# A change to a kernel

A Trainium2 kernel in raw Bass. Each change is traced through the code before it is run; then its result is given, and at the end why.

## The inputs

The reference program's inputs, by name, type and shape:

~~~text
x: float32 [50000, 160]
src: int32 [25000]
dst: int32 [25000]
edge_attr_10: float32 [25000, 10]
edge_attr_16: float32 [25000, 16]
edge_attr_4: float32 [25000, 4]
edge_attr_8: float32 [25000, 8]
node_vec1: float32 [50000, 1]
node_vec1_n2: float32 [50000, 1]
node_vec1_n3: float32 [50000, 1]
L0_gnn_W_sc_s: float32 [64, 64]
L0_gnn_W_sc_v: float32 [32, 32]
L0_gnn_W1_s: float32 [64, 64]
L0_gnn_W1_v: float32 [32, 32]
L0_gnn_W2_s: float32 [96, 64]
L0_gnn_W2_v: float32 [96, 32]
L0_gnn_W3: float32 [96, 1]
L0_gnn_fcW1: float32 [8, 64]
L0_gnn_fcW2: float32 [64, 192]
L1_gnn_W_si0: float32 [64, 64]
L1_gnn_W_si1: float32 [32, 32]
L1_gnn_W_l1_0: float32 [64, 64]
L1_gnn_W_l1_1: float32 [32, 32]
L1_gnn_W_l2_00: float32 [64, 64]
L1_gnn_W_l2_10: float32 [32, 64]
L1_gnn_W_l2_01: float32 [64, 32]
L1_gnn_W_l2_11: float32 [32, 32]
L1_gnn_W_fc1: float32 [10, 100]
L1_gnn_W_fc2: float32 [100, 192]
L2_gnn_Wfc1: float32 [16, 64]
L2_gnn_Wfc2: float32 [64, 192]
L2_gnn_Wsc0: float32 [64, 64]
L2_gnn_Wsc1: float32 [32, 32]
L2_gnn_Wl1_0: float32 [64, 64]
L2_gnn_Wl1_1: float32 [32, 32]
L2_gnn_Wl2_s: float32 [96, 64]
L2_gnn_Wl2_v: float32 [96, 32]
L2_gnn_Wa: float32 [96, 1]
L3_gnn_Ws_sc_a: float32 [64, 64]
L3_gnn_Wv_sc_a: float32 [32, 32]
L3_gnn_Ws_sc_c: float32 [64, 64]
L3_gnn_Wv_sc_c: float32 [32, 32]
L3_gnn_Ws_l1_a: float32 [64, 64]
L3_gnn_Wv_l1_a: float32 [32, 32]
L3_gnn_Ws_l1_c: float32 [64, 64]
L3_gnn_Wv_l1_c: float32 [32, 32]
L3_gnn_W_fc1: float32 [10, 100]
L3_gnn_W_fc2: float32 [100, 192]
L3_gnn_Ws_l2_a: float32 [96, 96]
L3_gnn_Wv_l2_a: float32 [96, 96]
L3_gnn_Ws_l2_c: float32 [96, 96]
L3_gnn_Wv_l2_c: float32 [96, 96]
L3_gnn_Ws_l3: float32 [96, 64]
L3_gnn_Wv_l3: float32 [96, 32]
~~~

## The kernel

This version passes the check below. Parts that the changes do not touch are left out, as marked.

~~~python
import numpy as np
import concourse.bass as bass
from concourse import mybir
from contextlib import ExitStack
N_NODES, N_EDGES = 50000, 25000
S, V = 64, 32
F = S + 3 * V
XW = F + 4
CH = 128
P = 128
BT = 4
NBLK = 100
NP = NBLK * BT * P
NPAIR = 98
NT = 2 * NPAIR
EP = NT * P
EA = 38
RING = 8
TRING = 4
SQRT_LAG = [2, 2, 2, 3]
APPLY_LAG = [4, 3, 3, 4]
STORE_LAG = [5, 4, 4, 5]
A_LEAD = [5, 2, 2, 2]
QUAD = 4
NRING = 8
X_EARLY = 4
OUT_LAG = 7
XGR = 4
AW = 2 + F
AW3 = 2 * F
MW = 24
MF = 96
MC = 4 * MF
# ... lines 34 to 36 left out
XC = 4 + 2 * F + 4 + 2 * 30
EA_AT = 2 * F + 8
W1C = 2 * F
SCC = BT * F + S
FAR = 262144.0
R3 = float(1.0 / np.sqrt(3.0))
C_S, C_X = float(np.sin(np.pi / 8.0)), float(np.cos(np.pi / 8.0))
EPS = 1e-5
SORT_COLS = 784
ZN, ZRUNS = 2592, 25
Z_FIRST, Z_OPEN, Z_PER_PAIR = 9, 4, 3
TWO_PI_HI = 6.28125
TWO_PI_LO = float(2 * np.pi - 6.28125)
GUESS = float(0x5f3759df)
ROUND = 12582912.0
r = lambda n: float(1.0 / np.sqrt(float(n)))
LAYERS = [
# ... lines 54 to 62 left out
NAMES = [
# ... lines 64 to 74 left out
PACKED = [L["hid"] == 64 for L in LAYERS]
FC1C = [P if PACKED[l] else 2 * P for l in range(4)]
FC2C = [384 if PACKED[l] else 192 for l in range(4)]
WAT, WCOLS = [], 0
for l, L in enumerate(LAYERS):
    at = {}
    for key, width in (('fc1', FC1C[l]), ('fc2', FC2C[l]), ('w1', W1C * L["groups"])):
        at[key] = WCOLS
# ... lines 83 to 85 left out
SC_ALL = sum(SCC * m["groups"] for m in LAYERS)
L2_AT, W2_AT, SMALL = 0, 480, 480 + 3 * W2C
V_BLOCKS = [(0, MF, 0, 32), (1, 0, 32, MF), (2, 64, 0, 64), (3, 0, 64, MF), (4, 32, 0, MF)]
# ... lines 89 to 93 left out
        n, at, G = NAMES[l], WAT[l], L["groups"]
# ... lines 95 to 128 left out
def back(k, turn, lag, ring=RING):
    return (k - lag) % ring, turn + (k - lag) // ring
def steps(eng, first, last, steady, body, ring=RING):
    lo, hi = steady
    for q in range(first, lo):
        body(q, q % ring, q // ring)
    with eng.Fori(0, (hi - lo) // ring) as i:
        for k in range(ring):
            body(i * ring + (lo + k), k, i + lo // ring)
    for q in range(hi, last):
        body(q, q % ring, q // ring)
def within(q, lo, hi):
    return lo <= q < hi if isinstance(q, int) else True
def wait(eng, sem, value):
    if isinstance(value, int) and value <= 0:
        return
    eng.wait_ge(sem, value)
def alone(eng, passed):
    eng.sem_inc(passed, 1)
def build(nc, nodes, front, back_rows, gate_rows, pairs, first4, eattr, main, small, self_rows, mark_rows, out):
    f32, i32, bf16 = mybir.dt.float32, mybir.dt.int32, mybir.dt.bfloat16
    ALU, ACT, AX = mybir.AluOpType, mybir.ActivationFunctionType, mybir.AxisListType
    ctx = ExitStack()
    with ctx:
        def sb(name, shape, dt=f32):
            return ctx.enter_context(nc.sbuf_tensor(name, shape, dt))
        def sem(name):
            return ctx.enter_context(nc.semaphore(name))
        def sems(name, n):
            return [sem(f"{name}{i}") for i in range(n)]
        xtab = [nodes] + [nc.dram_tensor(f"x_after_{l}", (NP, F), f32, kind="Internal").ap() for l in range(3)]
        agg = nc.dram_tensor("aggregates", (NP, AW), f32, kind="Internal").ap()
        rec_pairs = nc.dram_tensor("sorted_pairs", (EP, 2), i32, kind="Internal").ap()
        rec_attr = nc.dram_tensor("sorted_attr", (EP, EA), f32, kind="Internal").ap()
        rec_first4 = nc.dram_tensor("sorted_first4", (EP, 4), f32, kind="Internal").ap()
        flag_row = nc.dram_tensor("run_flags", (1, EP), bf16, kind="Internal").ap()
        dst_row0 = nc.dram_tensor("given_dst", (1, EP), f32, kind="Internal").ap()
        wide = sb("wide", [P, EP])
        flags_all = wide[:, 0:EP // 2].bitcast(bf16)
        meta_all = sb("meta_all", [P, NPAIR, MW])
        dst_index = sb("dst_index", [P, NPAIR, 2], i32)
        index_ring = sb("index_ring", [P, XGR, 2], i32)
        mark_ring = sb("mark_ring", [P, XGR, 2, 4])
        dst_marks = sb("dst_marks", [P, NPAIR, 2, 4])
        dst_count = sb("dst_count", [P, NPAIR, 2])
        ident = sb("ident", [P, P])
        ones = sb("ones", [P, 1])
# ... lines 176 to 178 left out
        gate_all = sb("gate_all", [P, NBLK * BT * 3])
# ... lines 180 to 185 left out
        meta = sb("meta", [P, RING, MW])
        xg = sb("xg", [P, XGR, XC])
# ... lines 188 to 192 left out
        arena = sb("arena", [P, NRING * BT * (F + AW)])
# ... lines 194 to 198 left out
        tot = arena[:, o4:o4 + TRING * 2 * (2 + AW3)].rearrange("p (r t c) -> p r t c", r=TRING, t=2)
# ... lines 200 to 206 left out
        attr = sb("attr", [P, NRING, BT, 3])
# ... lines 208 to 213 left out
        gates = sb("gates", [P, NRING, BT, 2])
# ... lines 215 to 217 left out
        def part(a, n, rows=NPAIR):
            return arena[0:rows, a:a + n]
# ... lines 220 to 230 left out
        dst1 = part(3028, 256)
# ... lines 232 to 237 left out
        later1 = part(7020, 256)
# ... lines 239 to 246 left out
        sort_attr = arena[:, 6952:6952 + EA]
        attr_rows = wide[0:NPAIR, EP // 2:EP // 2 + 256 * 4]
        blank = arena[:, 7424:7424 + ZN]
        raw = nT[:, :, :].rearrange("p b c -> p (b c)")[:, 0:SMALL]
        count_last, count_whole, count_past = (part(6720 + NPAIR * n, NPAIR, 1) for n in range(3))
        L2_STRIP = P + 3 * MF
        l2_rows = arena[:, 5364:5364 + 2 * L2_STRIP]
        two_banks = [ctx.enter_context(nc.psum_tensor(f"bank{i}", [P, 1024], f32)) for i in range(4)]
        bank = [two_banks[i // 2][:, (i % 2) * 512:(i % 2) * 512 + 512] for i in range(8)]
        passed_any = sem("passed")
        passed = {e: passed_any for e in ("sp", "gp", "pe", "dve", "act")}
# ... lines 258 to 275 left out
        CHAIN_FLAGS = 9
        counts_ready, counts_turned = sem("counts_ready"), sem("counts_turned")
        blank_ready = sem("blank_ready")
        zeroed = sems("zeroed", Z_OPEN)
        marks_kept = sem("marks_kept")
        marks_in, index_ready, count_chain, dst_ready = sems("marks_in", XGR), sem("index_ready"), sem("count_chain"), sem("dst_ready")
        extra_gated, tot_summed = sem("extra_gated"), sem("tot_summed")
        meta_in, ea_in = sems("meta_in", RING), sems("ea_in", XGR)
        gathered, spread = sems("gathered", RING), sems("spread", RING)
        turned, turned_out = sem("turned"), sem("turned_out")
        h_ready, h_act, f_ready, w_ready = sem("h_ready"), sem("h_act"), sem("f_ready"), sem("w_ready")
        y_ready, wy_ready, dprod_ready, msg_ready = sem("y_ready"), sem("wy_ready"), sem("dprod_ready"), sem("msg_ready")
        fa_out, f_summed, f_free = sem("fa_out"), sem("f_summed"), sem("f_free")
        msg_turned, scanned = sem("msg_turned"), sem("scanned")
        tot_ready, tot_out = sems("tot_ready", 2), sems("tot_out", 2)
        half_done = sem("half_done")
        TRIG_OPS, ROOT_OPS = 7, 12
        x_in, a_in, stored = sems("x_in", NRING), sems("a_in", NRING), sems("stored", NRING)
        nturned, nturned_out, sc_ready = sem("nturned"), sem("nturned_out"), sem("sc_ready")
        abs_ready, first_added, attr_copied = sem("abs_ready"), sem("first_added"), sem("attr_copied")
# ... lines 296 to 303 left out
        slot_uses = [len(range(k, NPAIR, RING)) for k in range(RING)]
        EDGE_STEADY = (RING, 96)
        FIRST_STEADY = (2 * RING, 96)
        NODE_STEADY = (NRING, 96)
        LOADS_STEADY = (NRING, 88)
        def edge_count(l, q):
            return q + (l * NPAIR + 1)
        def slot_count(l, k, turn):
            return turn + (l * slot_uses[k] + 1)
        def given_count(l, k, turn):
            return turn * (RING // XGR) + (k // XGR + l * len(range(k % XGR, NPAIR, XGR)) + 1)
        def node_count(l, b):
            return b + (l * NBLK + 1)
        node_uses = [len(range(k, NBLK, NRING)) for k in range(NRING)]
        def node_slot(l, k, turn):
            return turn + (l * node_uses[k] + 1)
        def bank_of(G, k, j):
            if G == 2:
                return bank[4 + j], 0
            return (bank[4 + 2 * (k % 2)], j * F) if j < 3 else (bank[5 + 2 * (k % 2)], 0)
# ... lines 324 to 327 left out
        def _(sp):
# ... lines 329 to 341 left out
            def bring_flags(c, landed):
                sp.dma_start(flags_all[:, c * piece:(c + 1) * piece], flag_row[:, c * piece:(c + 1) * piece].to_broadcast([P, piece]))\
                    .then_inc(landed, 16)
            bring_flags(0, flags_in_first)
            for l in range(4):
                L = LAYERS[l]
                def edge_loads(q, k, turn):
                    if within(q, 0, NPAIR):
                        pair = q if isinstance(q, int) else sp.snap(q)
                        ea = rec_attr.rearrange("(q t p) c -> p q t c", t=2, p=P)
                        if l or within(q, RING, NPAIR):
                            wait(sp, spread[k], slot_count(l, k, turn - 1) * 32)
                        alone(sp, passed["sp"])
                        sp.dma_start(meta[:, k, :], meta_all[:, bass.ds(pair, 1), :]
                                     .rearrange("p o c -> p (o c)")).then_inc(meta_in[k], 16)
                        wait(sp, turned, edge_count(l, q - XGR))
                        alone(sp, passed["sp"])
                        sp.dma_start(xg[:, k % XGR, EA_AT:XC].rearrange("p (t c) -> p t c", t=2)[:, :, 0:L["rad"]],
# ... lines 360 to 377 left out
                def row_load(b, k):
                    at = b if isinstance(b, int) else sp.snap(b)
                    sp.dma_start(xn[:, place(k)], xrows[bass.ds(at, 1)].rearrange("o p c -> (o p) c")).then_inc(x_in[k], 16)
                for k in range(NRING if l else 0):
                    sp.wait_ge(stored[k], 16 * l * node_uses[k])
                if l == 0:
                    for n in range(Z_OPEN):
                        sp.wait_ge(zeroed[n], 16 * len(range(n, ZRUNS, Z_OPEN)))
                for k in range(X_EARLY):
                    row_load(k, k)
                for k in range(RING):
                    sp.wait_ge(spread[k], 32 * slot_uses[k] * (l + 1))
                def aggregate_load(b, k):
                    at = b if isinstance(b, int) else sp.snap(b)
                    if l in (0, 3):
                        wait(sp, x_added, b + ({0: 1, 3: NBLK + 1}[l] - NRING) if not isinstance(b, int) or b >= NRING else 0)
                    elif not isinstance(b, int) or b >= NRING:
                        wait(sp, sc_ready, 2 * (b + (l * NBLK + 1 - NRING)))
                    alone(sp, passed["sp"])
                    sp.dma_start(an[:, k].rearrange("p t c -> p (t c)"),
                                 arows[bass.ds(at, 1)].rearrange("o p c -> (o p) c")).then_inc(a_in[k], 16)
                def node_loads(b, k, turn):
                    if isinstance(b, int) and b == 0:
# ... lines 401 to 422 left out
        def _(gp):
# ... lines 424 to 454 left out
            gp.engine_nop().then_inc(records_ready, 1)
            gp.wait_ge(meta_ready, 1)
            for l in range(4):
                def edge_moves(q, k, turn):
                    if within(q, 0, NPAIR):
                        gp.wait_ge(meta_in[k], slot_count(l, k, turn) * 16)
                        wait(gp, turned, edge_count(l, q - XGR))
                        if l == 0:
                            wait(gp, y_ready, edge_count(l, q - XGR))
                        alone(gp, passed["gp"])
                        for t in range(2):
                            at = bass.IndirectOffsetOnAxis(ap=meta[:, k, t:t + 1].bitcast(i32), axis=0)
                            if l == 0:
                                gp.indirect_dma_start(xg[:, k % XGR, t * XW:(t + 1) * XW], None, (front, back_rows)[t], at).then_inc(gathered[k], 16)
                            else:
                                gp.indirect_dma_start(xg[:, k % XGR, 4 + t * F:4 + (t + 1) * F], None, xtab[l], at).then_inc(gathered[k], 16)
                    if within(q, 6, NPAIR + 6):
                        kk, tt = back(k, turn, 6)
                        if l == 0 and isinstance(q, int) and q == 6:
                            for n in range(Z_OPEN):
                                gp.wait_ge(zeroed[n], 16 * len(range(n, ZRUNS, Z_OPEN)))
                        if l < 3:
                            gp.wait_ge(tot_out[1], edge_count(l, q - 6))
                        else:
                            gp.wait_ge(tot_summed, q - 5)
                        alone(gp, passed["gp"])
                        for t in range(2):
                            at = bass.IndirectOffsetOnAxis(ap=meta[:, kk, 2 + t:3 + t].bitcast(i32), axis=0)
                            gp.indirect_dma_start(agg, at, tot[:, kk % TRING, t, 0:AW], None,
                                                  bounds_check=NP - 1, oob_is_err=False).then_inc(spread[kk], 16)
                for k in range(NRING):
                    wait(gp, stored[k], l * node_uses[k] * 16)
                steps(gp, 0, NPAIR + 6, EDGE_STEADY, edge_moves)
                if l == 0:
                    gp.wait_ge(gates_in, 16)
                def bring_gates(b, k):
                    at = b * (BT * 3)
                    if not isinstance(b, int):
                        at = gp.snap(at)
                    wait(gp, y_sum, node_count(l, b + 1 - NRING))
                    alone(gp, passed["gp"])
                    gp.tensor_copy(attr[:, k:k + 2].rearrange("p r t c -> p (r t c)"), gate_all[:, bass.ds(at, 2 * BT * 3)])\
                        .then_inc(attr_copied, 2)
# ... lines 498 to 532 left out
                def make_gates(b, k):
                    four = slice(k, k + QUAD)
                    wait(gp, y_sum, b + (QUAD - NRING))
                    gp.wait_ge(sin_ready, b + QUAD)
                    alone(gp, passed["gp"])
                    for n in range(2):
                        last = gp.tensor_tensor(gates[:, four, :, n], waves[:, four, n], attr[:, four, :, 0], ALU.mult)
                    last.then_inc(gates_ready, QUAD)
                def bring_marks(q, k, turn):
                    slot, use = k % XGR, turn * 2 + k // XGR
                    if within(q, XGR, NPAIR + XGR):
                        before = q - XGR if isinstance(q, int) else gp.snap(q - XGR)
                        gp.wait_ge(marks_in[slot], use * 32)
                        alone(gp, passed["gp"])
                        gp.tensor_copy(dst_marks[:, bass.ds(before, 1), :, :].rearrange("p o t c -> p (o t c)"),
                                       mark_ring[:, slot, :, :].rearrange("p t c -> p (t c)")).then_inc(marks_kept, 1)
                    if within(q, 0, NPAIR):
                        pair = q if isinstance(q, int) else gp.snap(q)
                        gp.tensor_copy(index_ring[:, slot, :], dst_index[:, bass.ds(pair, 1), :].rearrange("p o t -> p (o t)")).then_inc(index_ready, 1)
                        gp.wait_ge(index_ready, q + 1)
                        alone(gp, passed["gp"])
                        for t in range(2):
                            at = bass.IndirectOffsetOnAxis(ap=index_ring[:, slot, t:t + 1], axis=0)
                            gp.indirect_dma_start(mark_ring[:, slot, t, :], None, mark_rows, at).then_inc(marks_in[slot], 16)
                def gate_and_add(b, k, turn):
                    part = k % QUAD
                    ahead = QUAD - part
                    coming = (b + ahead, (k + ahead) % NRING, turn + (k + ahead) // NRING)
                    def angle_steps(*which):
                        if within(b, 0, NBLK - QUAD):
                            for n in which:
                                angle_step(n, *coming)
                    if part == 0:
                        if isinstance(b, int) and b == 0:
                            for n in range(7):
                                angle_step(n, b, k, turn)
                        make_gates(b, k)
                    angle_steps(*((), (0,), (3,), (6,))[part])
                    gp.wait_ge(gates_ready, b + 1)
                    gp.wait_ge(a_in[k], node_slot(l, k, turn) * 16)
                    alone(gp, passed["gp"])
                    row = an[:, k, :, 2:AW]
                    x = xn[:, place(k)].rearrange("p (t c) -> p t c", t=BT)
                    gp.tensor_tensor(row, row, gates[:, k, :, 0:1].to_broadcast([P, BT, F]), ALU.mult).then_inc(gated, 1)
                    angle_steps(*((), (1,), (4,), ())[part])
                    gp.wait_ge(gated, b + 1)
                    gp.wait_ge(nturned, node_count(l, b))
                    alone(gp, passed["gp"])
                    gp.tensor_tensor(x, x, row, ALU.add).then_inc(x_added, 1)
                    angle_steps(*((), (2,), (5,), ())[part])
                def add_both(b, k, turn):
                    kk, tt = back(k, turn, 1, NRING)
                    if within(b, 0, NBLK):
                        gp.wait_ge(a_in[k], node_slot(l, k, turn) * 16)
                        gp.wait_ge(nturned, node_count(l, b))
                        alone(gp, passed["gp"])
                        x = xn[:, place(k)].rearrange("p (t c) -> p t c", t=BT)
                        gp.tensor_tensor(x, x, an[:, k, :, 2:AW], ALU.add).then_inc(x_added, 1)
                    if within(b, 1, NBLK + 1):
                        gp.wait_ge(second_gated, b)
                        gp.wait_ge(x_added, b + NBLK)
                        alone(gp, passed["gp"])
                        x = xn[:, place(kk)].rearrange("p (t c) -> p t c", t=BT)
                        gp.tensor_tensor(x[:, 3], x[:, 3], second[:, kk % XGR, 1], ALU.add).then_inc(first_added, 1)
                        gp.wait_ge(first_added, b)
                        alone(gp, passed["gp"])
                        gp.tensor_tensor(x[:, 2:4], x[:, 2:4], second[:, kk % XGR, 2:4], ALU.add).then_inc(second_added, 1)
                def node_moves(b, k, turn):
                    if l and k % 2 == 0 and within(b, 0, NBLK):
                        bring_gates(b, k)
                    if l == 0:
                        gate_and_add(b, k, turn)
                    if l == 1:
                        bring_marks(b, k, turn)
                    if l == 3:
                        add_both(b, k, turn)
                steps(gp, 0, NBLK + (0, NPAIR + XGR - NBLK, 0, 1)[l], NODE_STEADY, node_moves, NRING)
        @block.tensor
        def _(pe):
            pe.wait_ge(ident_ready, 2)
            pe.wait_ge(viol_ready, 1)
            nc.tensor.matmul(bank[0][0:1, 0:1], viol, ones[0:NPAIR, 0:1], start=True, stop=True).then_inc(viol_summed, 1)
            for t in range(2):
                last = nc.tensor.transpose(bank[1][:, t * NPAIR:(t + 1) * NPAIR], dst0[:, t * P:(t + 1) * P],
# ... lines 617 to 626 left out
            last.then_inc(cols_turned, 1)
            pe.wait_ge(counts_ready, 1)
            nc.tensor.transpose(bank[0][0:1, 0:NPAIR], count1[:, 255:256], ident[0:NPAIR, 0:NPAIR])
            nc.tensor.transpose(bank[0][0:1, P:P + NPAIR], run1[:, 255:256], ident[0:NPAIR, 0:NPAIR]).then_inc(counts_turned, 1)
            o = L2_AT
            pe.wait_ge(weights_in, 32)
            for j in range(4):
# ... lines 634 to 654 left out
            for l in range(4):
                L = LAYERS[l]
                G = L["groups"]
# ... lines 658 to 740 left out
                def node_products(b, k, turn):
# ... lines 742 to 757 left out
                    if G == 1:
                        A, B = bank[4 + 2 * (kk % 2)], bank[5 if l == 0 else 5 + 2 * (kk % 2)]
                        fresh = l == 0
                        def last_tile():
                            if not fresh:
                                mm(B[:, 0:F], ident[:, :], an[:, kk, 3, 2:AW], start=True, stop=False)
                            mm(B[:, 0:F], turned_x[4], sc[l][:, 3 * F + S:4 * F + S], start=fresh, stop=False)
                            mm(B[:, 0:S], turned_x[3], sc[l][:, 3 * F:3 * F + S], start=False, stop=True).then_inc(sc_ready, 1)
# ... lines 766 to 781 left out
                    else:
                        two = lambda ap, n: ap.rearrange("p (g c) -> p g c", c=n)
                        W = two(sc[l], SCC)
                        def product(j, lo, hi, c, at, **flags):
                            return mm(two(bank[4 + j][:, 0:2 * F], F)[:, :, lo:hi], turned_x[c], W[:, :, at:at + hi - lo], **flags)
# ... lines 787 to 804 left out
        def _(act):
# ... lines 806 to 809 left out
            def clear(run):
                act.dma_start(zrows[run], blank).then_inc(zeroed[run % Z_OPEN], 16)
# ... lines 812 to 817 left out
            for l in range(4):
                L = LAYERS[l]
                G = L["groups"]
                tb = [bank[4], bank[7]] if G == 1 else [bank[7], bank[7]]
                def edge_copies(q, k, turn):
# ... lines 823 to 827 left out
                    if within(q, 0, NPAIR):
                        act.wait_ge(turned, edge_count(l, q))
                        wait(act, f_ready, edge_count(l, q - 2))
                        nc.scalar.activation(xT[:, k2, :], bank[0][:, 0:3 * P], ACT.Copy).then_inc(turned_out, 1)
                    def totals(t):
                        kk, tt = back(k, turn, 4)
                        act.wait_ge(tot_ready[t], edge_count(l, q - 4))
                        if t == 0 and (l or within(q, 8, NPAIR + 8)):
                            wait(act, spread[k], slot_count(l, k, turn - 1) * 32)
                        if l < 2:
                            last = nc.scalar.activation(tot[:, kk % TRING, t, 0:AW], tb[t][:, 0:AW], ACT.Copy)
                        elif l == 2:
                            nc.scalar.activation(of_extra[:, t:t + 1], tb[t][:, 0:1], ACT.Copy,
                                                 scale=meta[:, kk, 18 + 3 * t:19 + 3 * t]).then_inc(extra_gated, 1)
                            act.wait_ge(extra_gated, 2 * q - (7 - t))
                            alone(act, passed["act"])
                            last = nc.scalar.activation(tot[:, kk % TRING, t, 2:AW], tb[t][:, 2:AW], ACT.Copy,
                                                        scale=of_extra[:, t:t + 1])
                        else:
                            for g in range(2):
                                last = nc.scalar.activation(tot[:, kk % TRING, t, 2 + g * F:2 + (g + 1) * F], tb[t][:, g * F:(g + 1) * F],
                                                            ACT.Copy, scale=meta[:, kk, 19 + 3 * t + g:20 + 3 * t + g])
                        last.then_inc(tot_out[t], 1)
                    if within(q, 4, NPAIR + 4):
                        totals(0)
# ... lines 853 to 865 left out
                        width = FC1C[l]
                        nc.scalar.activation(hT[:, k2, 0:width], bank[1][:, 0:width],
                                             ACT.Silu if L["silu"] else ACT.Relu, scale=L["hs"]).then_inc(h_act, 1)
                steps(act, 0, NPAIR + 4, EDGE_STEADY, edge_copies)
                def sines(b, k):
                    four = slice(k, k + QUAD)
                    act.wait_ge(trig_ready, b + QUAD)
                    wait(act, gates_ready, b + (QUAD - NRING))
                    nc.scalar.activation(trig[:, four, 0], trig[:, four, 5], ACT.Abs).then_inc(abs_ready, QUAD)
                    nc.scalar.activation(waves[:, four, 0, :], trig[:, four, 5], ACT.Sin)
                    act.wait_ge(abs_ready, b + QUAD)
                    nc.scalar.activation(waves[:, four, 1, :], trig[:, four, 0], ACT.Sin, scale=-1.0,
                                         bias=half_pi[:, :]).then_inc(sin_ready, QUAD)
# ... lines 879 to 922 left out
        def _(dve):
            count = [0]
            def link(ins):
                count[0] += 1
                ins.then_inc(chain, 1)
                dve.wait_ge(chain, count[0])
# ... lines 929 to 950 left out
            with dve.If(unsorted > 0):
# ... lines 952 to 958 left out
                CH = EP // SORT_COLS
# ... lines 960 to 962 left out
                    def then(ins, at):
                        ins.then_inc(sort_chain, 1)
                        dve.wait_ge(sort_chain, at)
                        alone(dve, passed["dve"])
# ... lines 967 to 1006 left out
            link(nc.vector.tensor_tensor_scan(count1, same1, later1, 0.0, ALU.mult, ALU.add))
            link(nc.vector.memset(later1, 0.0))
            link(nc.vector.tensor_tensor_scan(run1, same1, later1, 1.0, ALU.mult, ALU.add))
            dve.engine_nop().then_inc(counts_ready, 1)
            dve.wait_ge(cols_turned, 2)
            four = lambda b: b[:, 0:4 * NPAIR].rearrange("p (f q) -> p f q", f=4)
            by_field = lambda ap: ap.rearrange("p q f -> p f q")
# ... lines 1014 to 1040 left out
            last.then_inc(l2_copied, 1)
            dve.wait_ge(counts_turned, 1)
            nc.vector.tensor_copy(count_last, bank[0][0:1, 0:NPAIR])
            link(nc.vector.tensor_copy(count_whole, bank[0][0:1, P:P + NPAIR]))
            link(nc.vector.tensor_tensor_scan(count_past[:, 1:NPAIR], count_whole[:, 0:NPAIR - 1], count_last[:, 0:NPAIR - 1],
                                              0.0, ALU.mult, ALU.add))
            dve.engine_nop().then_inc(counts_ready, 1)
# ... lines 1048 to 1057 left out
            for l in range(4):
                L = LAYERS[l]
                G = L["groups"]
                def scale_self():
                    dve.wait_ge(sc_in, 16 * (l + 1))
                    for g in range(G):
                        for t in range(BT):
                            o = g * SCC + t * F
                            s_end = o + (2 * S if t == 3 else S)
                            in_place(sc[l][:, o:s_end], L["sc"])
                            last = in_place(sc[l][:, s_end:s_end + 3 * V], L["scv"])
                    last.then_inc(sc_scaled, 1)
# ... lines 1070 to 1153 left out
                def node_vectors(b, k, turn):
# ... lines 1155 to 1161 left out
                    R = rstd[:, ka:ka + 2, :]
# ... lines 1163 to 1189 left out
                    def inverse():
                        if l and within(b, late, NBLK + late):
                            dve.wait_ge(std_ready, b + ((l - 1) * NBLK + 1 - late))
                            nc.vector.reciprocal(rstd[:, ki, :], std[:, ki, :]).then_inc(rstd_ready, 1)
                    def negated_mean():
                        if l and within(b, late, NBLK + late):
                            dve.wait_ge(rstd_ready, b + ((l - 1) * NBLK + 1 - late))
                            stt(out=shift[:, ki, :], in0=mv[:, ki, :, 0], scalar=-1.0, in1=rstd[:, ki, :],
                                op0=ALU.mult, op1=ALU.mult).then_inc(shift_ready, 1)
                    def products():
                        if l == 0:
                            dve.wait_ge(gates_ready, b + 1)
                        else:
                            dve.wait_ge(attr_copied, node_count(l, b))
                        if l in (0, 3):
                            dve.wait_ge(x_added, b + {0: 1, 3: NBLK + 1}[l])
                        alone(dve, passed["dve"])
                        if l == 3:
                            dve.wait_ge(sc_ready, base + 1)
                            for g in range(2):
                                for j in range(2):
                                    if g == 1:
                                        dve.wait_ge(half_done, b * 3 + (j + 1))
                                    row = xn[:, place(k), j * F:(j + 1) * F]
                                    stt(out=row, in0=bank[4 + j][:, g * F:(g + 1) * F], scalar=attr[:, k, j, g:g + 1], in1=row,
                                        op0=ALU.mult, op1=ALU.add).then_inc(half_done if g == 0 else y_stt, 1)
                            dve.wait_ge(sc_ready, base + 2)
                            row = xn[:, place(k), 2 * F:3 * F]
                            stt(out=row, in0=bank[6][:, 0:F], scalar=attr[:, k, 2, 0:1], in1=row,
                                op0=ALU.mult, op1=ALU.add).then_inc(half_done, 1)
                            return
                        for d, tiles in enumerate(((3,), (0, 1, 2)) if l == 0 else ((0, 1), (2, 3))):
                            dve.wait_ge(sc_ready, base + (d + 1))
                            for j in tiles:
                                gate = gates[:, k, j, 1:2] if l == 0 else attr[:, k, j, 0:1]
                                ob, o = (bank[5], 0) if l == 0 and j == 3 else bank_of(G, k, j)
                                row = xn[:, place(k), j * F:(j + 1) * F]
                                last = stt(out=row, in0=ob[:, o:o + F], scalar=gate, in1=row, op0=ALU.mult, op1=ALU.add)
                                if j == tiles[-1]:
                                    last.then_inc(y_stt, 1)
                                root()
                    def statistics(ks):
                        for j in range(BT):
                            last = nc.vector.bn_stats(stats[:, ks % 2, j, :], xn[:, place(ks), j * F:(j + 1) * F])
                            if j == BT - 1:
                                last.then_inc(stats_ready, 1)
                            root()
                            if j == 0:
                                inverse()
                            if j == 2:
                                negated_mean()
                    def moments(ks):
                        for j in range(BT):
                            last = nc.vector.bn_aggr(mv[:, ks, j, :], stats[:, ks % 2, j, :])
                            if j == BT - 1:
                                last.then_inc(mv_ready, 1)
                            root(2 if j == BT - 1 else 1)
# ... lines 1247 to 1270 left out
                    dve.wait_ge(stats_ready, node_count(l, b))
                    alone(dve, passed["dve"])
                    moments(k)
                steps(dve, 0, NBLK + (2 if l == 3 else 1), NODE_STEADY, node_vectors, NRING)
                if l == 1:
                    dve.wait_ge(marks_kept, NPAIR)
                    done = [0]
                    def then(ins):
                        done[0] += 1
                        ins.then_inc(count_chain, 1)
                        dve.wait_ge(count_chain, done[0])
                    per_tile = meta_all[:, :, 18:24].rearrange("p q (t c) -> p q t c", t=2)
# ... lines 1283 to 1290 left out
def kernel(**inputs):
# ... lines 1292 to 1294 left out
    rows = lambda n, fill=0: np.full((n, 1), fill)
# ... lines 1296 to 1299 left out
    wide = np.concatenate([marks, np.zeros((N_NODES, 1), np.float32)], axis=1)
    nodes, front, back_rows = below(x), below(np.concatenate([wide, x], axis=1)), below(np.concatenate([x, wide], axis=1))
# ... lines 1302 to 1313 left out
    given = {n: nc.dram_tensor(n, v.shape, mybir.dt.from_np(v.dtype), kind="ExternalInput").ap()
             for n, v in arrays.items()}
    out = nc.dram_tensor("out", (NP, F), mybir.dt.float32, kind="ExternalOutput").ap()
# ... lines 1317 to 1322 left out
~~~

## The check

Each version is built for the chip and then run in the instruction-level simulator with its race detector on. The run must end, and the outputs must be finite and agree with the reference within bounds. A version can fail by a data race, a semaphore race, a deadlock, NaN or inf, wrong values, a read of memory that it has not written, or a refusal by the build. The simulator fills memory that was never written with NaN and refuses most reads of bytes that still belong to an earlier tile.

## Change 1, to the kernel above

~~~diff
--- before.py
+++ after.py
@@ -17,6 +17,10 @@
 EA = 38
 RING = 8
 TRING = 4
+LRING = 32
+HELD = (1, 2)
+SCATTER_LAG = 8
+OWN_GATES = 32
 SQRT_LAG = [2, 2, 2, 3]
 APPLY_LAG = [4, 3, 3, 4]
 STORE_LAG = [5, 4, 4, 5]
@@ -132,9 +136,10 @@
     lo, hi = steady
     for q in range(first, lo):
         body(q, q % ring, q // ring)
-    with eng.Fori(0, (hi - lo) // ring) as i:
-        for k in range(ring):
-            body(i * ring + (lo + k), k, i + lo // ring)
+    if hi > lo:
+        with eng.Fori(0, (hi - lo) // ring) as i:
+            for k in range(ring):
+                body(i * ring + (lo + k), k, i + lo // ring)
     for q in range(hi, last):
         body(q, q % ring, q // ring)
 def within(q, lo, hi):
@@ -167,8 +172,8 @@
         flags_all = wide[:, 0:EP // 2].bitcast(bf16)
         meta_all = sb("meta_all", [P, NPAIR, MW])
         dst_index = sb("dst_index", [P, NPAIR, 2], i32)
-        index_ring = sb("index_ring", [P, XGR, 2], i32)
-        mark_ring = sb("mark_ring", [P, XGR, 2, 4])
+        needed = sb("needed", [1, NBLK], i32)
+        held = wide[:, EP // 2:EP // 2 + LRING * 2 * AW].rearrange("p (r t c) -> p r t c", r=LRING, t=2)
         dst_marks = sb("dst_marks", [P, NPAIR, 2, 4])
         dst_count = sb("dst_count", [P, NPAIR, 2])
         ident = sb("ident", [P, P])
@@ -247,6 +252,8 @@
         sort_attr = arena[:, 6952:6952 + EA]
         attr_rows = wide[0:NPAIR, EP // 2:EP // 2 + 256 * 4]
         blank = arena[:, 7424:7424 + ZN]
+        block_ends = part(10020, NBLK)
+        begun = part(10120, NBLK)
         raw = nT[:, :, :].rearrange("p b c -> p (b c)")[:, 0:SMALL]
         count_last, count_whole, count_past = (part(6720 + NPAIR * n, NPAIR, 1) for n in range(3))
         L2_STRIP = P + 3 * MF
@@ -277,8 +284,8 @@
         counts_ready, counts_turned = sem("counts_ready"), sem("counts_turned")
         blank_ready = sem("blank_ready")
         zeroed = sems("zeroed", Z_OPEN)
-        marks_kept = sem("marks_kept")
-        marks_in, index_ready, count_chain, dst_ready = sems("marks_in", XGR), sem("index_ready"), sem("count_chain"), sem("dst_ready")
+        marks_in, count_chain, dst_ready = sem("marks_in"), sem("count_chain"), sem("dst_ready")
+        needed_ready, landed = sem("needed_ready"), sem("landed")
         extra_gated, tot_summed = sem("extra_gated"), sem("tot_summed")
         meta_in, ea_in = sems("meta_in", RING), sems("ea_in", XGR)
         gathered, spread = sems("gathered", RING), sems("spread", RING)
@@ -349,8 +356,9 @@
                     if within(q, 0, NPAIR):
                         pair = q if isinstance(q, int) else sp.snap(q)
                         ea = rec_attr.rearrange("(q t p) c -> p q t c", t=2, p=P)
-                        if l or within(q, RING, NPAIR):
-                            wait(sp, spread[k], slot_count(l, k, turn - 1) * 32)
+                        freed = edge_count(l, q - RING) if not isinstance(q, int) or q >= RING else edge_count(l, -1)
+                        wait(sp, msg_ready, freed)
+                        wait(sp, tot_out[1], freed)
                         alone(sp, passed["sp"])
                         sp.dma_start(meta[:, k, :], meta_all[:, bass.ds(pair, 1), :]
                                      .rearrange("p o c -> p (o c)")).then_inc(meta_in[k], 16)
@@ -385,14 +393,23 @@
                         sp.wait_ge(zeroed[n], 16 * len(range(n, ZRUNS, Z_OPEN)))
                 for k in range(X_EARLY):
                     row_load(k, k)
-                for k in range(RING):
-                    sp.wait_ge(spread[k], 32 * slot_uses[k] * (l + 1))
+                if l in HELD:
+                    for t in range(2):
+                        sp.wait_ge(tot_out[t], edge_count(l, NPAIR - 1))
+                else:
+                    for k in range(RING):
+                        sp.wait_ge(spread[k], 32 * slot_uses[k] * (l + 1))
+                if l == HELD[0]:
+                    sp.wait_ge(needed_ready, 1)
                 def aggregate_load(b, k):
                     at = b if isinstance(b, int) else sp.snap(b)
                     if l in (0, 3):
                         wait(sp, x_added, b + ({0: 1, 3: NBLK + 1}[l] - NRING) if not isinstance(b, int) or b >= NRING else 0)
                     elif not isinstance(b, int) or b >= NRING:
                         wait(sp, sc_ready, 2 * (b + (l * NBLK + 1 - NRING)))
+                    if l in HELD:
+                        pairs_needed = sp.value_load(needed[0:1, bass.ds(at, 1)], min_val=1, max_val=NPAIR)
+                        sp.wait_ge(landed, pairs_needed + (l - HELD[0]) * NPAIR)
                     alone(sp, passed["sp"])
                     sp.dma_start(an[:, k].rearrange("p t c -> p (t c)"),
                                  arows[bass.ds(at, 1)].rearrange("o p c -> (o p) c")).then_inc(a_in[k], 16)
@@ -455,36 +472,56 @@
             gp.engine_nop().then_inc(records_ready, 1)
             gp.wait_ge(meta_ready, 1)
             for l in range(4):
-                def edge_moves(q, k, turn):
-                    if within(q, 0, NPAIR):
-                        gp.wait_ge(meta_in[k], slot_count(l, k, turn) * 16)
-                        wait(gp, turned, edge_count(l, q - XGR))
+                for k in range(NRING):
+                    wait(gp, stored[k], l * node_uses[k] * 16)
+                def gather(q):
+                    wait(gp, turned, edge_count(l, q - XGR))
+                    if l == 0:
+                        wait(gp, y_ready, edge_count(l, q - XGR))
+                    for t in range(2):
+                        at = bass.IndirectOffsetOnAxis(ap=meta_all[:, q, t:t + 1].bitcast(i32), axis=0)
                         if l == 0:
-                            wait(gp, y_ready, edge_count(l, q - XGR))
-                        alone(gp, passed["gp"])
-                        for t in range(2):
-                            at = bass.IndirectOffsetOnAxis(ap=meta[:, k, t:t + 1].bitcast(i32), axis=0)
-                            if l == 0:
-                                gp.indirect_dma_start(xg[:, k % XGR, t * XW:(t + 1) * XW], None, (front, back_rows)[t], at).then_inc(gathered[k], 16)
-                            else:
-                                gp.indirect_dma_start(xg[:, k % XGR, 4 + t * F:4 + (t + 1) * F], None, xtab[l], at).then_inc(gathered[k], 16)
-                    if within(q, 6, NPAIR + 6):
-                        kk, tt = back(k, turn, 6)
-                        if l == 0 and isinstance(q, int) and q == 6:
+                            gp.indirect_dma_start(xg[:, q % XGR, t * XW:(t + 1) * XW], None, (front, back_rows)[t], at).then_inc(gathered[q % RING], 16)
+                        else:
+                            gp.indirect_dma_start(xg[:, q % XGR, 4 + t * F:4 + (t + 1) * F], None, xtab[l], at).then_inc(gathered[q % RING], 16)
+                def scatter(p, t):
+                    if l < 3:
+                        gp.wait_ge(tot_out[t], edge_count(l, p))
+                    else:
+                        gp.wait_ge(tot_summed, p + 1)
+                    rows = held[:, p % LRING, t, :] if l in HELD else tot[:, p % TRING, t, 0:AW]
+                    at = bass.IndirectOffsetOnAxis(ap=meta_all[:, p, 2 + t:3 + t].bitcast(i32), axis=0)
+                    gp.indirect_dma_start(agg, at, rows, None, bounds_check=NP - 1, oob_is_err=False).then_inc(spread[p % RING], 16)
+                def has_landed(first, p):
+                    for k in range(RING):
+                        uses = len(range(k, p + 1, RING))
+                        if uses:
+                            gp.wait_ge(spread[k], slot_count(l, k, uses - 1) * 32)
+                    gp.sem_inc(landed, p + 1 - first)
+                if l in HELD:
+                    sent = 0
+                    for q in range(NPAIR):
+                        gather(q)
+                        while sent < (q - SCATTER_LAG + 1) * 4 // 3:
+                            scatter(sent // 2, sent % 2)
+                            sent += 1
+                    counted = 0
+                    for n in range(sent, 2 * NPAIR):
+                        scatter(n // 2, n % 2)
+                        if n % 2:
+                            has_landed(counted, n // 2 - 3)
+                            counted = n // 2 - 2
+                    has_landed(counted, NPAIR - 1)
+                else:
+                    for q in range(NPAIR + 6):
+                        if q < NPAIR:
+                            gather(q)
+                        if l == 0 and q == 6:
                             for n in range(Z_OPEN):
                                 gp.wait_ge(zeroed[n], 16 * len(range(n, ZRUNS, Z_OPEN)))
-                        if l < 3:
-                            gp.wait_ge(tot_out[1], edge_count(l, q - 6))
-                        else:
-                            gp.wait_ge(tot_summed, q - 5)
-                        alone(gp, passed["gp"])
-                        for t in range(2):
-                            at = bass.IndirectOffsetOnAxis(ap=meta[:, kk, 2 + t:3 + t].bitcast(i32), axis=0)
-                            gp.indirect_dma_start(agg, at, tot[:, kk % TRING, t, 0:AW], None,
-                                                  bounds_check=NP - 1, oob_is_err=False).then_inc(spread[kk], 16)
-                for k in range(NRING):
-                    wait(gp, stored[k], l * node_uses[k] * 16)
-                steps(gp, 0, NPAIR + 6, EDGE_STEADY, edge_moves)
+                        if q >= 6:
+                            for t in range(2):
+                                scatter(q - 6, t)
                 if l == 0:
                     gp.wait_ge(gates_in, 16)
                 def bring_gates(b, k):
@@ -538,22 +575,10 @@
                     for n in range(2):
                         last = gp.tensor_tensor(gates[:, four, :, n], waves[:, four, n], attr[:, four, :, 0], ALU.mult)
                     last.then_inc(gates_ready, QUAD)
-                def bring_marks(q, k, turn):
-                    slot, use = k % XGR, turn * 2 + k // XGR
-                    if within(q, XGR, NPAIR + XGR):
-                        before = q - XGR if isinstance(q, int) else gp.snap(q - XGR)
-                        gp.wait_ge(marks_in[slot], use * 32)
-                        alone(gp, passed["gp"])
-                        gp.tensor_copy(dst_marks[:, bass.ds(before, 1), :, :].rearrange("p o t c -> p (o t c)"),
-                                       mark_ring[:, slot, :, :].rearrange("p t c -> p (t c)")).then_inc(marks_kept, 1)
-                    if within(q, 0, NPAIR):
-                        pair = q if isinstance(q, int) else gp.snap(q)
-                        gp.tensor_copy(index_ring[:, slot, :], dst_index[:, bass.ds(pair, 1), :].rearrange("p o t -> p (o t)")).then_inc(index_ready, 1)
-                        gp.wait_ge(index_ready, q + 1)
-                        alone(gp, passed["gp"])
-                        for t in range(2):
-                            at = bass.IndirectOffsetOnAxis(ap=index_ring[:, slot, t:t + 1], axis=0)
-                            gp.indirect_dma_start(mark_ring[:, slot, t, :], None, mark_rows, at).then_inc(marks_in[slot], 16)
+                def bring_marks(q):
+                    for t in range(2):
+                        at = bass.IndirectOffsetOnAxis(ap=dst_index[:, q, t:t + 1], axis=0)
+                        gp.indirect_dma_start(dst_marks[:, q, t, :], None, mark_rows, at).then_inc(marks_in, 16)
                 def gate_and_add(b, k, turn):
                     part = k % QUAD
                     ahead = QUAD - part
@@ -598,15 +623,25 @@
                         alone(gp, passed["gp"])
                         gp.tensor_tensor(x[:, 2:4], x[:, 2:4], second[:, kk % XGR, 2:4], ALU.add).then_inc(second_added, 1)
                 def node_moves(b, k, turn):
-                    if l and k % 2 == 0 and within(b, 0, NBLK):
+                    if l == 3 and k % 2 == 0 and within(b, 0, NBLK):
                         bring_gates(b, k)
                     if l == 0:
                         gate_and_add(b, k, turn)
-                    if l == 1:
-                        bring_marks(b, k, turn)
                     if l == 3:
                         add_both(b, k, turn)
-                steps(gp, 0, NBLK + (0, NPAIR + XGR - NBLK, 0, 1)[l], NODE_STEADY, node_moves, NRING)
+                if l in HELD:
+                    gp.sem_inc(attr_copied, OWN_GATES)
+                    marked = 0
+                    for b in range(OWN_GATES, NBLK, 2):
+                        while l == 1 and marked < NPAIR and 66 + 2.6 * marked < 3.4 * (b - 3):
+                            bring_marks(marked)
+                            marked += 1
+                        bring_gates(b, b % NRING)
+                    if l == 1:
+                        for q in range(marked, NPAIR):
+                            bring_marks(q)
+                else:
+                    steps(gp, 0, NBLK + (l == 3), NODE_STEADY, node_moves, NRING)
         @block.tensor
         def _(pe):
             pe.wait_ge(ident_ready, 2)
@@ -627,6 +662,7 @@
             last.then_inc(cols_turned, 1)
             pe.wait_ge(counts_ready, 1)
             nc.tensor.transpose(bank[0][0:1, 0:NPAIR], count1[:, 255:256], ident[0:NPAIR, 0:NPAIR])
+            nc.tensor.matmul(bank[0][0:1, 3 * P:3 * P + NBLK], ones[0:NPAIR, 0:1], begun, start=True, stop=True)
             nc.tensor.transpose(bank[0][0:1, P:P + NPAIR], run1[:, 255:256], ident[0:NPAIR, 0:NPAIR]).then_inc(counts_turned, 1)
             o = L2_AT
             pe.wait_ge(weights_in, 32)
@@ -832,20 +868,25 @@
                     def totals(t):
                         kk, tt = back(k, turn, 4)
                         act.wait_ge(tot_ready[t], edge_count(l, q - 4))
-                        if t == 0 and (l or within(q, 8, NPAIR + 8)):
+                        slot = (q - 4) % LRING if l in HELD else kk % TRING
+                        to = held if l in HELD else tot
+                        if l in HELD:
+                            if t == 0 and q - 4 >= LRING:
+                                wait(act, spread[kk], slot_count(l, kk, tt - LRING // RING) * 32)
+                        elif t == 0 and (l or within(q, 8, NPAIR + 8)):
                             wait(act, spread[k], slot_count(l, k, turn - 1) * 32)
                         if l < 2:
-                            last = nc.scalar.activation(tot[:, kk % TRING, t, 0:AW], tb[t][:, 0:AW], ACT.Copy)
+                            last = nc.scalar.activation(to[:, slot, t, 0:AW], tb[t][:, 0:AW], ACT.Copy)
                         elif l == 2:
                             nc.scalar.activation(of_extra[:, t:t + 1], tb[t][:, 0:1], ACT.Copy,
                                                  scale=meta[:, kk, 18 + 3 * t:19 + 3 * t]).then_inc(extra_gated, 1)
                             act.wait_ge(extra_gated, 2 * q - (7 - t))
                             alone(act, passed["act"])
-                            last = nc.scalar.activation(tot[:, kk % TRING, t, 2:AW], tb[t][:, 2:AW], ACT.Copy,
+                            last = nc.scalar.activation(to[:, slot, t, 2:AW], tb[t][:, 2:AW], ACT.Copy,
                                                         scale=of_extra[:, t:t + 1])
                         else:
                             for g in range(2):
-                                last = nc.scalar.activation(tot[:, kk % TRING, t, 2 + g * F:2 + (g + 1) * F], tb[t][:, g * F:(g + 1) * F],
+                                last = nc.scalar.activation(to[:, slot, t, 2 + g * F:2 + (g + 1) * F], tb[t][:, g * F:(g + 1) * F],
                                                             ACT.Copy, scale=meta[:, kk, 19 + 3 * t + g:20 + 3 * t + g])
                         last.then_inc(tot_out[t], 1)
                     if within(q, 4, NPAIR + 4):
@@ -866,7 +907,7 @@
                         width = FC1C[l]
                         nc.scalar.activation(hT[:, k2, 0:width], bank[1][:, 0:width],
                                              ACT.Silu if L["silu"] else ACT.Relu, scale=L["hs"]).then_inc(h_act, 1)
-                steps(act, 0, NPAIR + 4, EDGE_STEADY, edge_copies)
+                steps(act, 0, NPAIR + 4, (NPAIR + 4, NPAIR + 4) if l in HELD else EDGE_STEADY, edge_copies)
                 def sines(b, k):
                     four = slice(k, k + QUAD)
                     act.wait_ge(trig_ready, b + QUAD)
@@ -1007,6 +1048,10 @@
             link(nc.vector.tensor_tensor_scan(count1, same1, later1, 0.0, ALU.mult, ALU.add))
             link(nc.vector.memset(later1, 0.0))
             link(nc.vector.tensor_tensor_scan(run1, same1, later1, 1.0, ALU.mult, ALU.add))
+            nc.vector.memset(later1, 1.0)
+            link(nc.vector.memset(begun, float(BT * P)))
+            link(nc.vector.tensor_tensor_scan(block_ends, later1[:, 0:NBLK], begun, 0.0, ALU.mult, ALU.add))
+            link(nc.vector.tensor_scalar(begun, block_ends, dst1[:, 0:1], None, ALU.is_gt))
             dve.engine_nop().then_inc(counts_ready, 1)
             dve.wait_ge(cols_turned, 2)
             four = lambda b: b[:, 0:4 * NPAIR].rearrange("p (f q) -> p f q", f=4)
@@ -1041,6 +1086,7 @@
             last.then_inc(l2_copied, 1)
             dve.wait_ge(counts_turned, 1)
             nc.vector.tensor_copy(count_last, bank[0][0:1, 0:NPAIR])
+            nc.vector.tensor_scalar(needed[:, :], bank[0][0:1, 3 * P:3 * P + NBLK], 1.0, None, ALU.max).then_inc(needed_ready, 1)
             link(nc.vector.tensor_copy(count_whole, bank[0][0:1, P:P + NPAIR]))
             link(nc.vector.tensor_tensor_scan(count_past[:, 1:NPAIR], count_whole[:, 0:NPAIR - 1], count_last[:, 0:NPAIR - 1],
                                               0.0, ALU.mult, ALU.add))
@@ -1199,7 +1245,7 @@
                     def products():
                         if l == 0:
                             dve.wait_ge(gates_ready, b + 1)
-                        else:
+                        elif l == 3 or not isinstance(b, int) or b >= OWN_GATES:
                             dve.wait_ge(attr_copied, node_count(l, b))
                         if l in (0, 3):
                             dve.wait_ge(x_added, b + {0: 1, 3: NBLK + 1}[l])
@@ -1221,7 +1267,12 @@
                         for d, tiles in enumerate(((3,), (0, 1, 2)) if l == 0 else ((0, 1), (2, 3))):
                             dve.wait_ge(sc_ready, base + (d + 1))
                             for j in tiles:
-                                gate = gates[:, k, j, 1:2] if l == 0 else attr[:, k, j, 0:1]
+                                if l == 0:
+                                    gate = gates[:, k, j, 1:2]
+                                elif isinstance(b, int) and b < OWN_GATES:
+                                    gate = gate_all[:, b * BT * 3 + 3 * j:b * BT * 3 + 3 * j + 1]
+                                else:
+                                    gate = attr[:, k, j, 0:1]
                                 ob, o = (bank[5], 0) if l == 0 and j == 3 else bank_of(G, k, j)
                                 row = xn[:, place(k), j * F:(j + 1) * F]
                                 last = stt(out=row, in0=ob[:, o:o + F], scalar=gate, in1=row, op0=ALU.mult, op1=ALU.add)
@@ -1271,9 +1322,9 @@
                     dve.wait_ge(stats_ready, node_count(l, b))
                     alone(dve, passed["dve"])
                     moments(k)
-                steps(dve, 0, NBLK + (2 if l == 3 else 1), NODE_STEADY, node_vectors, NRING)
+                steps(dve, 0, NBLK + (2 if l == 3 else 1), (OWN_GATES, 96) if l in HELD else NODE_STEADY, node_vectors, NRING)
                 if l == 1:
-                    dve.wait_ge(marks_kept, NPAIR)
+                    dve.wait_ge(marks_in, 16 * NT)
                     done = [0]
                     def then(ins):
                         done[0] += 1
~~~

### Trace

1. The diff in order.
   - Constants: `LRING = 32`, `HELD = (1, 2)`, `SCATTER_LAG = 8`, `OWN_GATES = 32`.
   - `steps` skips an empty loop.
   - SBUF: `index_ring` and `mark_ring` go; `needed` [1,100] i32 arrives; `held` is a view of `wide`; `block_ends` and `begun` are views of `arena`.
   - Semaphores: `marks_kept` and `index_ready` go, `marks_in` becomes one, `needed_ready` and `landed` are new.
   - SP: `meta` slots are freed by `msg_ready` and `tot_out[1]`; aggregate loads of layers 1 and 2 wait on `landed`.
   - Pool: the edge loop is unrolled, indices come from `meta_all`, scatters come from `held`, and marks and gates are interleaved.
   - PE: one matmul into bank 0, columns 384 to 483.
   - ACT: `totals` writes `held` in layers 1 and 2, with a wait 32 pairs back.
   - DVE: block counts, and gates read from `gate_all` for the first 32 blocks.

2. Space and views. AW = 162 and EP = 25088. `held` starts at 12544 and takes 32*2*162 = 10368 floats, ending at 22912, inside `wide` and past `flags_all`. `arena` has 8*4*322 = 10304 columns. `blank` ends at 10016, `block_ends` covers 10020 to 10119 and `begun` 10120 to 10219. No printed view overlaps them. `attr_rows` overlaps `held`, but it is used before layer 0.

3. Is `begun` complete when PE reads it? The two memsets precede `link(nc.vector.tensor_tensor_scan(block_ends, ...))`, and the second memset is linked behind the first on the strict FIFO Vector queue. The scan of 512s gives 512, 1024, ..., 51200. `ALU.is_gt` is linked, and then `counts_ready` rises. The ones-matmul sums 98 rows, giving the pairs that begin below each block's end. It is one start/stop group amid transposes, so clearing bits in bank 0 harms no open sum. DVE reads it after `counts_turned`, incremented by the later transpose. `needed` is clamped to at least 1, matching `min_val=1`.

4. Is the needed count sufficient? Destinations are sorted. A pair not counted has its first destination at or past the block end, so none of its rows falls in the block. A run spanning pairs keeps the same destination as the next pair's first row, which is counted. The logical dependency is right provided `landed` is true.

5. `landed` arithmetic. At q = 97 the gather loop stops with `sent` = 90*4//3 = 120, so pairs 0 to 59 are sent. At n = 121, pair 60 is sent and `has_landed(0, 57)` adds 58. At n = 123 it adds one. At n = 195, p = 94 and `counted` becomes 95; the last call adds 3. The total is 98 per layer, agreeing with `(l - HELD[0]) * NPAIR`.

6. `attr_copied`. Each held layer adds 32 and then 34 copies of 2, for 100. At b = 32 in layer 1 DVE wants 133 and receives 134 after the first copy. The `stored` waits at the layer's head put all earlier copies behind it. The first 32 blocks read `gate_all` at b*12+3j, which the copy would have brought to `attr[:, k, j, 0:1]`. Integer b below 32 is guaranteed by the steady range `(OWN_GATES, 96)`, whose 64 blocks are eight turns of eight.

7. Removed `meta_in` wait on Pool. Pool now reads only `meta_all`, ready after `meta_ready`. Whether PE or DVE leaned on `gathered` to know that `meta` had landed lies in left-out lines (edge_products, edge_vectors). For freeing the slot, q = 8 in layer 1 waits `msg_ready` and `tot_out[1]` for 99, which covers the reads of pair 0's `meta`.

8. Marks. 196 gathers each add 16, and DVE waits `16 * NT` = 3136, the whole total. Different gathers cannot stand in for one another at that value. `dst_index` is read in place and no ring slot is reused.

9. `arena` reuse. In layers 1 and 2 SP no longer waits on `spread` before loading `an`; the scatter sources sit in `held`, and the last `tot_out` values are awaited. In layer 3 `tot` is used again, and `spread[k]` is waited at the old counts. The `agg` rewrite by the next layer still sits behind `stored`.

10. `spread` semaphores. There are eight, indexed p % 8, and each pair adds 32 from two SWDGE scatters. In the old code ACT waited for pair p-4 before writing pair p's total, so pair p+8's scatter could not be issued until pair p's had landed: one pair per semaphore in flight. Does that remain? In held layers `scatter(p, t)` waits only `tot_out[t]`, and ACT waits on `spread` only when `q - 4 >= LRING`, at a distance of 32. Whether pair 8 may be issued while pair 0 is in flight, both on `spread[0]`, is the question. Nothing in `scatter` or `gather` waits on `spread`.

11. First wait that meets this: layer 1, ACT, q = 36, kk = 0, tt = 4, so `slot_count(1, 0, 0) * 32` = (13+1)*32 = 448. The base is 13*32 = 416. Pair 0 supplies 32, and pairs 8 and 16 add to the same semaphore. The gathers gate on `turned`, so Pool at q = 36 to 41 has sent up to (41-7)*4//3 = 45 scatters, which is pairs 0 to 21 and one of pair 22. The question is whether increments of pair 8 can bring 448 while one SDMA engine of pair 0 still reads `held` slot 0.

12. Is there another order between pairs 0 and 8? Both go on Pool's queue. The Trainium skill's DMA page says the sixteen engines finish independently, and that with two DMAs in flight on one semaphore the later one's early completions fill the count. It calls for one semaphore per in-flight slot. `tot_out` of a pair orders its production, not its own landing. No printed line alone closes this.

13. The same in `has_landed(0, 57)`: for k = 2, uses = 7, pair 50 being the last. Pairs 58, 59 and 60 have been sent and share `spread[2]`, `spread[3]` and `spread[4]` with 50, 51 and 52. Pair 58's `tot_out` proves pair 26's slot. The question is whether the wait for 50 can be met by 58, so that `landed` then releases an aggregate load early. The same question goes for later calls.

14. Weighing. Counts, views and values close. The likely fault is the shared `spread` semaphore: ACT's wait at 448 and the `has_landed` waits may be met by different increments. It would be a race of the semaphore first, with a data race on `held` or `agg` as its consequence. A detector that takes one Pool queue as in order would let it through, and that is the main doubt. The hidden `meta` waits come second. The forecast is a semaphore race in layer 1.

Verdict before the run: it fails with a semaphore race (chance of passing: 36 in 100).

### Result

The version passed the check. It also gave the right result on a Trainium2 chip.

## Why change 1 passed

A near version failed with a data race:

~~~text
RaceCondition: Single-core race (core 0)
WRITE(arena) without proper synchronization with prior op READ(arena) which is DVE instruction #4160, but this WRITE is only synchronized with DVE instructions through #4151. The current op is SDMA packets on HWDGE queue of SP (qSPDynamicHW) engines 0,1,2,3,4,5,6,7,8,9,10,11,12,13,14,15 (#613 on engine 0).
Prior Instruction I-23120 : DVE TensorTensor out=[dt.float32@msg_set:[[1536, 128], [96, 8], [1, 64]]] in=[dt.float32@arena_set+512:[[10304, 128], [96, 8], [1, 64]], dt.float32@bank1_set+512:[[1024, 128], [160, 2], [0, 4], [1, 64]]] op=AluOpType.mult 
[cut]
~~~

From that version to this one:

~~~diff
--- before.py
+++ after.py
@@ -394,5 +394,8 @@
                 for k in range(X_EARLY):
                     row_load(k, k)
-                if l not in HELD:
+                if l in HELD:
+                    for t in range(2):
+                        sp.wait_ge(tot_out[t], edge_count(l, NPAIR - 1))
+                else:
                     for k in range(RING):
                         sp.wait_ge(spread[k], 32 * slot_uses[k] * (l + 1))
~~~

The weakest place is SP's move from the edge phase to the node phase in layers 1 and 2. `aggregate_load` writes `an`, in `arena`, which DVE also reads in the edge phase. The kernel before the change waited there for every `spread`. Now `landed` gates each load, and it can release early: after pair 60 is sent, `has_landed(0, 57)` posts 58, while `needed` may be as low as 1. SP's last `edge_loads` wait on `msg_ready` reaches only pair 97 - 8 = 89. Neither orders the last pairs.

The passing version keeps `sp.wait_ge(tot_out[t], edge_count(l, NPAIR - 1))` for both t, which is 196 in layer 1 and 294 in layer 2. Pair 97's totals come after its messages are made and consumed, so DVE's edge reads are over; the links through PE are partly unprinted, but the pass agrees.

The near version lacks only these lines. Its message names an SP HWDGE write to `arena`, ordered with DVE through #4151 only, against the DVE multiply #4160 that reads `arena` and writes `msg`. The write may be the first `aggregate_load` or a `row_load` of a later slot: only the `X_EARLY` first row loads are seen to stand before the wait in both versions, and the body of `node_loads` and the views of `xn` and `an` are left out. The deciding rule, that a write needs an order with every earlier read of those bytes, comes from the message.

The trace in hindsight. Steps 10 to 13 led to the wrong forecast. They took a later pair's increments on a shared `spread[p % RING]` as something the check would refuse; the run reported no such race. The arithmetic holds: 448 at q = 36, and pairs 50 and 58 both on `spread[2]`. The Trainium skill's DMA page does warn that early completions of a later DMA can meet such a wait. The passing version still shares `spread[p % RING]` between pairs p and p + 8. The one chip run came out right.

Step 9 quoted the right wait in half a sentence and explained it by the scatter sources in `held`. It never asked which DVE reads of `arena` the removed `spread` waits had also covered. Setting `landed`, which may release at 58, beside `freed`, which stops at pair 89, would have shown that the two `tot_out` waits carry the whole phase change.

To carry over. When a wait for a whole phase is replaced by finer per-block counts, list every engine that still touches the shared buffer at that point and find the wait that covers its last access, apart from the data dependency the new count expresses.
